# A change to a kernel

A Trainium2 kernel in raw Bass. Each change is traced through the code before it is run; then its result is given, and at the end why.

## The inputs

From the reference program:

~~~python
kernel_name = 'mk_adj_resnorm_d4_adj_r2_ce3f48'
~~~

The reference program's inputs, by name, type and shape:

~~~text
x: float32 [5120, 64]
adj: float32 [5120, 5120]
L0_gnn_W_u: float32 [64, 64]
L0_gnn_diag_u: float32 [2048]
L0_gnn_par_u: float32 [2]
L0_gnn_W_i: float32 [64, 64]
L0_gnn_diag_i: float32 [3072]
L0_gnn_par_i: float32 [2]
L0_gnn_ln_gamma: float32 [64]
L0_gnn_ln_beta: float32 [64]
L2_gnn_W: float32 [128, 64]
L2_gnn_b: float32 [64]
L3_gnn_weight: float32 [4, 64, 64]
L3_gnn_bias: float32 [64]
~~~

## The kernel

This version passes the check below. Parts that the changes do not touch are left out, as marked.

~~~python
from contextlib import ExitStack
import concourse.bass as bass
from concourse import mybir
F32 = mybir.dt.float32
ALU = mybir.AluOpType
ACT = mybir.ActivationFunctionType
AX = mybir.AxisListType
P = 128
LN_EPS = 1e-5
L2_EPS = 1e-12
def build(nc, x, adj, w_u, diag_u, par_u, w_i, diag_i, par_i, gamma, beta, l2_w, l2_b, l3_w, l3_b, out):
    N, F = x.shape
    BLK = 512
    NB = N // BLK
    TB = BLK // P
    NT = N // P
    UB = diag_u.shape[0] // BLK
    UT = UB * TB
    SWEEPS = 6
    HEAD = (0,) + (SWEEPS - 1) * (2,)
# ... lines 21 to 25 left out
    HT = TB // 2
    RING, NAT, NAT_FAR = 12, 6, 2
# ... lines 28 to 32 left out
    at_dram = nc.dram_tensor("a_transposed", [NB, NB, P, TB * BLK], F32, kind="Internal").ap()
    a_blocks = adj.rearrange("(t p) j -> p t j", p=P)
    x_rows = x.rearrange("(t p) f -> p t f", p=P)
    out_rows = out.rearrange("(t p) f -> p t f", p=P)
    ctx = ExitStack()
    with ctx:
        def sb(name, shape, dt=F32):
# ... lines 40 to 45 stand in the diff
        rows = sb("rows", [P, NT, F])
        part = sb("part", [P, N])
        row_part = sb("row_part", [P, NT, NB])
# ... lines 49 to 55 stand in the diff
        mean_var = sb("mean_var", [P, TB, nc.vector.BN_AGGR_DIM])
        row_sum = sb("row_sum", [P, TB])
# ... lines 58 to 72 stand in the diff
        par_prod = sb("par_prod", [P, 2])
        vec = sb("vec", [P, 4, F])
        minus_half = sb("minus_half", [P, TB])
        with nc.sbuf_tensor("nat_far", [P, NAT_FAR, TB, BLK], F32) as nat_far, \
                nc.sbuf_tensor("e", [P, NT, F], F32) as e_rows:
            pass
        vectors = sb("vectors", [P, NT, 2, F])
# ... lines 80 to 86 stand in the diff
        ps_both = ps_u
        ps_last_h = ps_h + [ps_u[1], ps_t[3]]
        ps_own = [ps_h, [ps_u[0], ps_t[2]]]
# ... lines 90 to 99 stand in the diff
        xw_odd = [ps[:, HT * P:HT * P + HT * F].rearrange("p (t f) -> p t f", t=HT) for ps in ps_h]
        consts_loaded = sem("consts_loaded")
        par_loaded = sem("par_loaded")
        weights_loaded = sem("weights_loaded")
        w_i_loaded = sem("w_i_loaded")
        x_loaded = [sem(f"x_loaded{i}") for i in range(NB)]
        ident_ready = sem("ident_ready")
# ... lines 107 to 109 left out
        xt_copied = sem("xt_copied")
        xw_ready = sem("xw_ready")
        xw_used = sem("xw_used")
# ... lines 113 to 129 left out
        own_copied = sem("own_copied")
        kept = sem("kept")
        own_added = sem("own_added")
        last_added = sem("last_added")
        y_added = sem("y_added")
        y_back = sem("y_back")
        y_used = sem("y_used")
        var_ready = sem("var_ready")
        pow_ready = sem("pow_ready")
        rows_ready = sem("rows_ready")
        out_centred = sem("out_centred")
        out_scaled = sem("out_scaled")
# ... lines 142 to 150 stand in the diff
        SPLIT = 4
        blocks = []
        after, mid, ahead = {}, {}, {}
        def then(what, s, r, where=None):
            after.setdefault(len(blocks), []).append((what, s, r))
            if where is not None:
                where.setdefault(len(blocks), []).append((what, s, r))
        for s in range(SWEEPS):
            head = HEAD[s]
            if s == SWEEPS - 1:
                for r in range(head + 1, NB):
                    blocks += [(s, r, q, END) for q in range(r)]
                    then("turn", s, r, mid)
                break
            if s == 0:
                for r in range(NB - 1):
                    blocks += [(s, r, q, BEGIN) for q in range(r + 1)]
                    then("keep", s, r)
                blocks += [(s, NB - 1, q, BEGIN) for q in range(NB - 1)]
            else:
                def diagonal(rows):
                    for r in rows:
                        blocks.append((s, r, r, BEGIN))
                        then("keep", s, r)
                for c in range(head):
                    diagonal([c])
                    blocks += [(s, r, c, BEGIN) for r in range(c + 1, head + 1)]
                    if c == 0 and s == LATE_HEAD:
                        then("turn", s, head, ahead)
                late = [head]
                for r in range(head + 1, NB - 1 if s in SLOW_ENDS else NB):
# ... lines 182 to 186 left out
                    then("turn", s, r, mid)
                    late.append(r)
                if s in SLOW_ENDS:
# ... lines 190 to 194 left out
                    then("turn", s, r, mid)
# ... lines 196 to 199 left out
            after_head = HEAD[s + 1]
# ... lines 201 to 203 left out
            then("keep", s, NB - 1)
            then("turn", s + 1, 0, mid)
            blocks += [(s + 1, r, 0, END) for r in range(1, after_head + 1)]
            blocks += second if s in (0, 1) else []
            for r in range(1, after_head + (0 if s + 1 == LATE_HEAD else 1)):
# ... lines 209 to 215 stand in the diff
                elif r < NB - 2:
                    b = turn_at[s, r + 1] + 3
                elif r == NB - 2:
                    b = turn_at[s, NB - 1]
# ... lines 220 to 232 stand in the diff
        def closes(b):
            return group[b] not in group[b + 1:]
# ... lines 235 to 240 stand in the diff
            return nat_far[:, n % NAT - (NAT - NAT_FAR)] if nat_slot(n) is None else blk[:, nat_slot(n)]
        left_turned = {n % RING: n for n in range(BLOCKS - RING, BLOCKS)}
        left_nat = {nat_slot(n): n for n in range(BLOCKS - NAT, BLOCKS) if nat_slot(n) is not None}
        spans, span_of = [[(i, NB - 1), []] for i in range(NB)], []
        for b, (s, r, q, which) in enumerate(blocks):
            key = at(s, r), at(s, q)
# ... lines 247 to 249 left out
            if found:
                spans[found[-1]][1].append(b)
                span_of.append(found[-1])
            else:
                span_of.append(len(spans))
                spans.append([key, [b]])
# ... lines 256 to 262 stand in the diff
            elif left_turned[slot] < BLOCKS - NB:
                last_use[slot] = left_turned[slot] - BLOCKS
            else:
                last_use[slot] = spans[left_turned[slot] % NB][1][-1]
        loads = []
        load_no = [0] * NB
        for key, its in spans[NB:]:
            slot = min(range(SLOTS + (its[-1] < first_base)), key=lambda n: last_use[n])
            assert last_use[slot] < its[0]
            slot_of.append(slot)
            loads.append((key, slot, last_use[slot]))
            load_no.append(sum(1 for l in loads if l[1] == slot))
# ... lines 275 to 277 left out
        def half(k):
            return slice(k % 2 * F, (k % 2 + 1) * F)
        def y_parts(s, r):
            return slice(0, P) if s == SWEEPS - 1 or r <= HEAD[s] else half(s - 1)
        @block.sync
        def _(sp):
            for n in range(BLOCKS):
# ... lines 285 to 289 left out
                if n == 0:
                    for c in range(TB - 1):
                        sp.dma_start(nat(0)[:, c, :], a_blocks[:, c, 0:BLK]).then_inc(quarter_loaded[c], 16)
                    sp.dma_start(nat(0)[:, TB - 1, :], a_blocks[:, TB - 1, 0:BLK]).then_inc(nat_loaded[0], 16)
                else:
                    sp.dma_start(nat(n), a_blocks[:, i * TB:(i + 1) * TB, j * BLK:(j + 1) * BLK])\
                        .then_inc(nat_loaded[n % NAT], 16)
                if n < NB:
                    tiles = slice(n * TB, (n + 1) * TB)
                    sp.dma_start(rows[:, tiles, :], x_rows[:, tiles, :]).then_inc(x_loaded[n], 16)
# ... lines 300 to 320 left out
            for r in range(NB):
# ... lines 322 to 325 left out
                i = at(SWEEPS - 1, r)
                sp.dma_start(out_rows[:, i * TB:(i + 1) * TB, :], rows[:, i * TB:(i + 1) * TB, :])\
# ... lines 328 to 330 left out
        def _(pool):
            nc.gpsimd.memset(ident[:, :], 0.0).then_inc(ident_ready, 1)
            pool.wait_ge(ident_ready, 1)
            nc.gpsimd.affine_select(out=ident[:, :], in_=ident[:, :], compare_op=ALU.not_equal, fill=1.0,
                                    base=0, pattern=[[-1, P]], channel_multiplier=1).then_inc(ident_ready, 1)
# ... lines 336 to 340 left out
        def _(act):
            def const(dst, src, loaded=consts_loaded):
                act.dma_start(dst, src).then_inc(loaded, 16)
            const(diag_flat[0:UT, :], diag_u.rearrange("(t p) -> t p", p=P))
            const(diag_flat[UT:NT, :], diag_i.rearrange("(t p) -> t p", p=P))
            for h in range(2):
                const(w0[half(h), 0, :], w_u)
            const(par[:, 0, :], par_u.partition_broadcast(P), par_loaded)
            const(par[:, 1, :], par_i.partition_broadcast(P), par_loaded)
            act.wait_ge(ident_ready, 2)
            nc.scalar.activation(first_copy[:, :], ident[:, 0:1], ACT.Copy)
# ... lines 352 to 370 stand in the diff
                act.dma_start(at_dram[i, j], blk[:, n % RING].rearrange("p t n -> p (t n)"))\
                    .then_inc(at_stored[n % RING], 16)
            def n_stored(n):
                return max(0, n + 1 - max(0, LATE - n // NB))
            for n in range(BLOCKS):
# ... lines 376 to 378 left out
                for t in range(TB):
                    act.wait_ge(turned, TB * n + t + 1)
                    nc.scalar.activation(blk[:, n % RING, t, :], ps_t[t][:, :], ACT.Copy)\
# ... lines 382 to 387 left out
                    store(n)
                if n == 0:
                    for h in range(2):
                        const(w0[half(h), 1, :], w_i, w_i_loaded)
# ... lines 392 to 405 stand in the diff
                i = at(SWEEPS - 1, r)
                act.wait_ge(out_centred, r + 1)
                act.wait_ge(pow_ready, N_ROOTS - NB + r + 1)
                for t in range(TB):
                    mm = nc.scalar.activation(rows[:, i * TB + t, :], out_rows_centred[r % 2][:, t, :], ACT.Copy,
                                              scale=power_out[:, t:t + 1])
# ... lines 412 to 432 stand in the diff
            def turn_diag():
                pe.wait_ge(consts_loaded, 16 * N_CONSTS)
                pe.matmul(diag_in, diag_flat[:, :], ident[0:NT, 0:NT], start=True, stop=True)\
                    .then_inc(diag_turned, 1)
            def turn_x_in(i):
                pe.wait_ge(x_loaded[i], 16)
                if i > 1:
                    pe.wait_ge(xw_used, i - 1)
                for u in range(HT):
                    mm = pe.transpose(ps_h[i % 2][:, u * P:(u + 1) * P],
                                      rows[:, i * TB + 2 * u:i * TB + 2 * u + 2, :].rearrange("p t f -> p (t f)"),
                                      ident[:, :])
                mm.then_inc(xt_ready, 1)
            def times_w(i):
                pe.wait_ge(xt_copied, i + 1)
                if i > 0:
                    pe.wait_ge(xw_used, i)
                pe.wait_ge(w_i_loaded if i >= UB else consts_loaded, 32 if i >= UB else 16 * N_CONSTS)
                for t in range(TB):
                    xw_t = (xw_even if t % 2 == 0 else xw_odd[i % 2])[:, t // 2, :]
                    mm = pe.matmul(xw_t, x_in_turned[i % 2][half(t), t // 2 * P:(t // 2 + 1) * P],
                                   w0[half(t), int(i >= UB), :], start=True, stop=True)
                mm.then_inc(xw_ready, 1)
            def turn_block(n):
                pe.wait_ge(nat_loaded[n % NAT], 16 * (n // NAT + 1))
                for t in range(TB):
                    if n > 0:
                        pe.wait_ge(at_evacuated, TB * (n - 1) + t + 1)
                    for c in range(TB):
                        mm = pe.transpose(ps_t[t][:, c * P:(c + 1) * P], nat(n)[:, c, t * P:(t + 1) * P],
                                          ident[:, :])
                    mm.then_inc(turned, 1)
            def turn_first():
                for c in range(TB):
# ... lines 467 to 470 left out
                    for t in range(TB):
                        mm = pe.transpose(ps_t[t][:, c * P:(c + 1) * P], nat(0)[:, c, t * P:(t + 1) * P], ident[:, :])
                        if c == TB - 1:
                            mm.then_inc(turned, 1)
            def u_part(n):
# ... lines 476 to 481 left out
                for c in range(TB):
                    mm = pe.matmul(ps_u[j % 2][half(c), :], e_rows[:, i * TB + c, :], nat(n)[:, c, :],
                                   start=i == 0 and c < 2, stop=i == NB - 1 and c >= TB - 2)
                mm.then_inc(u_added, 1)
            def u_turn_back(j):
                pe.wait_ge(u_copied, j + 1)
                for t in range(TB):
                    mm = pe.transpose(ps_u[j % 2][:, t * P:(t + 1) * P], u_turned[:, t * P:(t + 1) * P], ident[:, :])
                mm.then_inc(u_back, 1)
            def h_part(n):
# ... lines 492 to 495 left out
                for t in range(TB):
                    mm = pe.matmul(ps_h[n % 2][half(t), :], u_rows[:, t, :], blk[:, n % RING, t, :],
                                   start=t < 2, stop=t >= TB - 2)
                mm.then_inc(multiplied, 1)
            for k in range(16):
                pe.transpose(ps_h[1][:, k % TB * P:(k % TB + 1) * P], ident[:, :], ident[:, :])
# ... lines 502 to 512 left out
            for p in range(COLUMN, BLOCKS // 2):
# ... lines 514 to 518 left out
                    turn_block(2 * p)
                turn_block(2 * p + 1)
                if p == BLOCKS // 2 - 1:
                    u_turn_back(NB - 1)
# ... lines 523 to 531 stand in the diff
                    pe.wait_ge(y_added, (NB - 1) * (s - 1) + r)
# ... lines 533 to 574 stand in the diff
                s, r, q, which = blocks[b]
                if load_no[span_of[b]] > 0:
                    pe.wait_ge(raw_loaded[slot_of[span_of[b]]], 16 * load_no[span_of[b]])
                if which != BEGIN:
                    pe.wait_ge(rows_ready, NB * s - q)
                if which in (BOTH, BEGIN):
                    pe.wait_ge(rows_ready, NB * s + q + 1)
# ... lines 582 to 591 stand in the diff
                    if r == 2 and s - 1 in SLOW_ENDS:
                        pe.wait_ge(last_added, SLOW_ENDS.index(s - 1) + 1)
                    ps, pr = (s, r - 2) if r > 2 else (s - 1, NB - (2 if r == 2 else 1))
                    if ps > 0:
                        pe.wait_ge(y_added, (NB - 1) * (ps - 1) + pr)
                        if n_kept(ps, pr) > 0:
                            pe.wait_ge(kept, n_kept(ps, pr))
                    elif r == 2:
                        pe.wait_ge(own_copied, NB - 1)
                if which == BEGIN:
                    bank = ps_own[s == 0][r % 2]
                else:
                    bank = ps_both[(r + 1) % 2 if which == LAST else r % 2]
                tiles = raw(slot_of[span_of[b]])
                for t in range(TB):
                    if t == HT:
                        for what, s_then, r_then in mid.get(b, ()):
                            DO[what](s_then, r_then)
                    vs = vectors[:, at(s, q) * TB + t]
                    first, last = start and t == 0, stop and t == TB - 1
                    if which == BOTH:
                        left, acc = vs.rearrange("p h f -> p (h f)"), bank[:, :]
                    else:
                        k = s if which == BEGIN else s - 1
                        left = vs[:, k % 2, :]
                        acc = bank[half(t), :]
                        first, last = start and t < 2, stop and t >= TB - 2
                    mm = pe.matmul(acc, left, tiles[:, t, :], start=first, stop=last)
                mm.then_inc(block_done, 1)
            def last_h_part(e):
# ... lines 622 to 625 left out
                for t in range(TB):
                    mm = pe.matmul(ps_last_h[e % len(ps_last_h)][half(t), :], u_last[:, t, :],
                                   blk[:, (BLOCKS - 1 - e) % RING, t, :],
                                   start=t < 2, stop=t >= TB - 2)
                mm.then_inc(last_h_done, 1)
# ... lines 631 to 634 left out
            for e in range(NB):
                i = NB - 1 - e
                pe.wait_ge(hy_ready, e + 1)
                if e > 1:
                    pe.wait_ge(y_used, e - 1)
                for t in range(TB):
                    mm = pe.transpose(ps_t[e % 2][:, t * P:(t + 1) * P],
                                      part[:, i * BLK + t * P:i * BLK + (t + 1) * P], ident[:, :])
                mm.then_inc(y_back, 1)
# ... lines 644 to 648 left out
                multiply_block(b)
            for what, s, r in mid.get(len(blocks), ()):
                DO[what](s, r)
        @block.vector
# ... lines 653 to 660 stand in the diff
                dve.wait_ge(xt_ready, i + 1)
                if i > 1:
                    dve.wait_ge(xw_ready, i - 1)
                V.tensor_copy(x_in_turned[i % 2], ps_h[i % 2][:, 0:HT * P]).then_inc(xt_copied, 1)
            def make_e(i):
                tiles = slice(i * TB, (i + 1) * TB)
                dve.wait_ge(xw_ready, i + 1)
                diag_i = diag[:, tiles].rearrange("p (t k) -> p k t", k=2)
                for k in range(2):
                    V.tensor_tensor(by_pairs(ta)[:, k], (xw_even, xw_odd[i % 2])[k],
                                    diag_i[:, k].unsqueeze(2).broadcast_to([P, HT, F]), ALU.mult)
                dve.drain().then_inc(xw_used, 1)
                V.tensor_tensor(e_rows[:, tiles, :], rows[:, tiles, :], ta[:, :, :], ALU.add).then_inc(e_ready, 1)
                dve.drain()
            def add_h(n):
                cols = slice(n % NB * BLK, (n % NB + 1) * BLK)
                dve.wait_ge(multiplied, n + 1)
                if n < NB:
                    V.tensor_copy(part[:, cols], ps_h[n % 2][:, :]).then_inc(h_added, 1)
                else:
                    V.tensor_tensor(part[:, cols], part[:, cols], ps_h[n % 2][:, :], ALU.add)\
                        .then_inc(h_added, 1)
            def copy_u(j):
                dve.wait_ge(u_added, NB * (j + 1))
                V.tensor_copy(u_turned[:, :], ps_u[j % 2][:, :]).then_inc(u_copied, 1)
            def copy_u_rows(j):
                dve.wait_ge(u_back, j + 1)
                V.reduce_sum((u_rows if j < NB - 1 else u_last)[:, :, :], back_halves[j % 2], AX.X).then_inc(u_ready, 1)
            def sum_rows(n):
                j, i = divmod(n, NB)
                dve.wait_ge(nat_loaded[n % NAT], 16 * (n // NAT + 1))
                V.reduce_sum(row_part[:, i * TB:(i + 1) * TB, j], nat(n), AX.X).then_inc(nat_summed, 1)
            def double_x(i):
                dve.wait_ge(weights_loaded, 16 * N_WEIGHTS)
                x_i = rows[:, i * TB:(i + 1) * TB, :]
                V.scalar_tensor_tensor(out=x_i, in0=x_i, scalar=2.0,
                                       in1=vec[:, 1, :].unsqueeze(1).broadcast_to([P, TB, F]),
                                       op0=ALU.mult, op1=ALU.add)
            copy_x_in(0)
            dve.wait_ge(par_loaded, 32)
            V.tensor_tensor(par_prod[:, :], par[:, :, 0], par[:, :, 1], ALU.mult)
            dve.drain()
            dve.wait_ge(diag_turned, 1)
            V.tensor_scalar(diag[:, 0:UT], diag_in[:, 0:UT], par_prod[:, 0:1], None, ALU.mult)
            V.tensor_scalar(diag[:, UT:NT], diag_in[:, UT:NT], par_prod[:, 1:2], None, ALU.mult)
            dve.drain()
# ... lines 707 to 729 left out
            dve.drain()
            roots = [0]
            def ask_root():
                dve.drain().then_inc(var_ready, 1)
                roots[0] += 1
                return roots[0]
            def over_rows(v):
                return v.unsqueeze(2).broadcast_to([P, TB, F])
            def vec_rows(k):
                return vec[:, k, :].unsqueeze(1).broadcast_to([P, TB, F])
            def rows_of(t, i):
                return t[:, i * TB:(i + 1) * TB]
            def vectors_of(k, i):
                return rows_of(vectors, i)[:, :, k % 2, :]
            def moments(src):
                for t in range(TB):
                    V.bn_stats(stats[:, t, :], src[:, t, :])
                dve.drain()
                for t in range(TB):
                    V.bn_aggr(mean_var[:, t, :], stats[:, t, :])
                dve.drain()
            def norm(src, dst, meanwhile=None):
                moments(src)
                V.tensor_scalar(power_in[:, :], mean_var[:, :, 1], LN_EPS, None, ALU.add)
                asked = ask_root()
                V.tensor_tensor(centred[:, :, :], src[:, :, :], over_rows(mean_var[:, :, 0]), ALU.subtract)
                dve.drain()
# ... lines 757 to 759 left out
                V.tensor_tensor(dst, centred[:, :, :], over_rows(power_out[:, :]), ALU.mult)
            def times_plus(dst, left, by_row, right):
                for t in range(TB):
                    V.scalar_tensor_tensor(out=dst[:, t, :], in0=left[:, t, :], scalar=by_row[:, t:t + 1],
                                           in1=right[:, t, :], op0=ALU.mult, op1=ALU.add)
            def end_l0(i, n, meanwhile=None, soon=None):
                x_i = rows_of(rows, i)
                dve.wait_ge(y_back, n + 1)
                V.reduce_sum(ta[:, :, :], y_halves[n % 2], AX.X)
                dve.drain().then_inc(y_used, 1)
                moments(ta)
                V.tensor_scalar(power_in[:, :], mean_var[:, :, 1], LN_EPS, None, ALU.add)
                asked = ask_root()
                for t in range(TB):
                    V.scalar_tensor_tensor(out=tb_[:, t, :], in0=ta[:, t, :], scalar=mean_var[:, t, 0:1],
                                           in1=vec[:, 0, :], op0=ALU.subtract, op1=ALU.mult)
                dve.drain()
                dve.wait_ge(pow_ready, asked)
                times_plus(ta, tb_, power_out, x_i)
                dve.drain()
                norm(ta, vectors_of(0, i), meanwhile)
                dve.drain().then_inc(rows_ready, 1)
            def end_l1(i, n, meanwhile=None, soon=None):
                x_i = vectors_of(0, i)
                V.tensor_scalar(tb_[:, :, :], x_i, 0.9, 1.0, ALU.mult, ALU.add)
                dve.wait_ge(y_back, n + 1)
                V.reduce_sum(tc[:, :, :], y_halves[n % 2], AX.X)
                dve.drain().then_inc(y_used, 1)
                V.scalar_tensor_tensor(out=ta[:, :, :], in0=tc[:, :, :], scalar=0.01, in1=x_i,
                                       op0=ALU.mult, op1=ALU.mult)
                dve.drain()
                V.reduce_sum(row_sum[:, :], ta[:, :, :], AX.X)
                dve.drain()
                V.tensor_tensor(ta[:, :, :], tb_[:, :, :], over_rows(row_sum[:, :]), ALU.subtract)
                dve.drain()
                if soon is not None:
# ... lines 796 to 816 stand in the diff
                dve.drain()
                V.reduce_sum(row_sum[:, :], ta[:, :, :], AX.X)
                dve.drain()
                V.tensor_scalar(power_in[:, :], row_sum[:, :], L2_EPS * L2_EPS, None, ALU.max)
                asked = ask_root()
                V.tensor_scalar(tc[:, :, :], tb_[:, :, :], 0.0, None, ALU.max)
                dve.drain()
                if soon is not None:
                    soon()
                if meanwhile is not None:
                    meanwhile()
                dve.wait_ge(pow_ready, asked)
                times_plus(tb_, tc, power_out, x_i)
# ... lines 830 to 863 stand in the diff
                    norm(ta, rows_of(rows, i), meanwhile)
                    dve.drain().then_inc(out_ready, 1)
                    return
                r = n - NB * (SWEEPS - 1)
                moments(ta)
                if r > 0:
                    dve.wait_ge(out_scaled, r)
                V.tensor_scalar(power_in[:, :], mean_var[:, :, 1], LN_EPS, None, ALU.add)
                ask_root()
                V.tensor_tensor(out_rows_centred[r % 2][:, :, :], ta[:, :, :], over_rows(mean_var[:, :, 0]), ALU.subtract)
                dve.drain().then_inc(out_centred, 1)
            ENDS = (None, end_l1, end_l2, end_t1, end_t2, end_l3)
            def add_last_h(e):
                cols = slice((NB - 1 - e) * BLK, (NB - e) * BLK)
                dve.wait_ge(last_h_done, e + 1)
                V.tensor_tensor(part[:, cols], part[:, cols], ps_last_h[e % len(ps_last_h)][:, :], ALU.add)
                dve.drain().then_inc(hy_ready, 1)
            def add_ahead(e):
                for k in range(1 if e == 0 else e + 2, min(e + 3, NB)):
                    add_last_h(k)
            add_last_h(0)
# ... lines 885 to 894 stand in the diff
            V.reciprocal(inv_deg[:, :], inv_deg[:, :])
# ... lines 896 to 917 stand in the diff
            def keep_both(s, r):
                cols, parts = slice(at(s, r) * BLK, (at(s, r) + 1) * BLK), half(s)
                dve.wait_ge(y_back, NB * s + r + 1)
# ... lines 921 to 940 stand in the diff
                            for k in early:
                                add_y(s, k)
                        if (s, r) in both_at:
                            add_last(s, r)
# ... lines 945 to 949 left out
                        elif r == 0 and s == SWEEPS - 1:
                            first_rows()
                            ENDS[s](i, n)
                        elif s == SWEEPS - 1 and r == 2:
# ... lines 954 to 959 left out
                        if (s, r) in in_both:
# ... lines 961 to 963 left out
def kernel(**inputs):
# ... lines 965 to 969 left out
    for name in _INS:
        a = np.ascontiguousarray(inputs[name])
        arrays[f"in_{name}"] = a
        args.append(nc.dram_tensor(f"in_{name}", a.shape, mybir.dt.from_np(a.dtype), kind="ExternalInput").ap())
# ... lines 974 to 977 left out
~~~

## The check

Each version is built for the chip and then run in the instruction-level simulator with its race detector on. The run must end, and the outputs must be finite and agree with the reference within bounds. A version can fail by a data race, a semaphore race, a deadlock, NaN or inf, wrong values, a read of memory that it has not written, or a refusal by the build. The simulator fills memory that was never written with NaN and refuses most reads of bytes that still belong to an earlier tile. The race detector takes semaphore waits and drains, with what follows from them, as order. Queue order serves between TensorE's matmuls and transposes, except in the row-tile case below; on another engine it does not order a compute instruction's write after an earlier compute instruction's read, whatever the distance. It also counts as data races, when nothing orders them, two engines on one PSUM bank and 32-partition quadrant, reads included; two matmuls from different row tiles of one tiling mode into one bank and quadrant; and two Pool instructions in which different Q7 cores both read or both write the same 16 partitions, the cores being counted from each operand's start partition. A wait on an engine's compute instruction covers its earlier compute instructions. Most reads of SBUF or PSUM bytes last written under another tensor's name are refused, padding included.

## Change 1, to the kernel above

~~~diff
--- before.py
+++ after.py
@@ -40,6 +40,8 @@
             return ctx.enter_context(nc.sbuf_tensor(name, shape, dt))
         def pb(name):
             return ctx.enter_context(nc.psum_tensor(name, [P, BLK], F32))
+        def two_banks(name):
+            return ctx.enter_context(nc.psum_tensor(name, [P, 2 * BLK], F32))
         def sem(name):
             return ctx.enter_context(nc.semaphore(name))
         blk = sb("blk", [P, SLOTS, TB, BLK])
@@ -49,7 +51,6 @@
         inv_deg = sb("inv_deg", [P, NT])
         u_rows = sb("u_rows", [P, TB, F])
         u_turned = sb("u_turned", [P, BLK])
-        x_turned = u_turned[0:F, :]
         ta, tb_, tc, centred = (sb(f"temp{k}", [P, TB, F]) for k in range(4))
         out_rows_centred = [centred, tb_]
         stats = sb("stats", [P, TB, nc.vector.BN_STATS_DIM])
@@ -58,15 +59,13 @@
         power_in = sb("power_in", [P, TB])
         power_out = sb("power_out", [P, TB])
         ident = sb("ident", [P, P])
-        ident2 = sb("ident2", [P, F])
         w0 = sb("w0", [P, 2, F])
         first_copy = sb("first_copy", [P, 1])
-        w2x = sb("w2x", [P, 2, F])
-        w3x = sb("w3x", [P, 3, F])
         x_close = sb("x_close", [P, TB, F])
         u_last = x_close
-        twice = sb("twice", [P, 2, F])
-        wide = sb("wide", [P, 2, 2, F])
+        turn2 = sb("turn2", [P, 2, F])
+        turn3 = sb("turn3", [P, 3, F])
+        w3_copy = sb("w3_copy", [P, F])
         diag_flat = sb("diag_flat", [NT, P])
         diag = sb("diag", [P, NT])
         par = sb("par", [P, 2, 2])
@@ -80,7 +79,8 @@
         with nc.sbuf_tensor("early_blk", [P, TB, BLK], F32) as early_blk:
             pass
         base = sb("base", [P, NT, F])
-        ps_t = [pb(f"ps_turn{k}") for k in range(TB)]
+        ps_pair = [two_banks(f"ps_turn{k}") for k in range(2)]
+        ps_t = [ps_pair[k // 2][:, k % 2 * BLK:(k % 2 + 1) * BLK] for k in range(TB)]
         ps_u = [pb(f"ps_u{k}") for k in range(2)]
         ps_h = [pb(f"ps_h{k}") for k in range(2)]
         back_halves = [ps[:, :].rearrange("p (t h f) -> p t f h", t=TB, h=2) for ps in ps_u]
@@ -90,10 +90,9 @@
         yw = [[ps_t[n][:, :].rearrange("p (t k f) -> p t k f", t=TB, k=2)[:, :, k, :] for k in range(2)]
               for n in range(2)]
         yw_wide = [ps_t[n][:, :].rearrange("p (t g) -> p t g", t=TB) for n in range(2)]
+        yw_three = [ps_pair[n][:, :].rearrange("p (t g) -> p t g", t=TB) for n in range(2)]
         y_halves = [ps_t[n][:, :].rearrange("p (t h f) -> p t f h", t=TB, h=2) for n in range(2)]
         ps_xt = ps_t[3]
-        xw = [ps_t[2][:, 0:HT * P].rearrange("p (t f) -> p t f", t=HT),
-              ps_t[3][:, HT * P:TB * P].rearrange("p (t f) -> p t f", t=HT)]
         x_in_turned = [u_turned[:, 0:HT * P], part[:, 0:HT * P]]
         diag_in = ps_u[0][:, 0:NT]
         xw_even = ps_u[1][:, 0:HT * F].rearrange("p (t f) -> p t f", t=HT)
@@ -142,9 +141,9 @@
         out_ready = sem("out_ready")
         stored = sem("stored")
         block = ctx.enter_context(nc.Block())
-        N_CONSTS, N_WEIGHTS = 4, 22
+        N_CONSTS, N_WEIGHTS = 4, 12
         N_ROOTS = 6 * NB
-        BASES = (1, 2)
+        MERGED = (1, 2)
         def at(s, r):
             return NB - 1 - r if s % 2 == 0 else r
         BOTH, END, BEGIN, LAST = range(4)
@@ -209,7 +208,7 @@
                 then("turn", s + 1, r, ahead if s + 1 < SWEEPS - 1 else mid)
         both_at = {(s, r): b for b, events in after.items() for what, s, r in events if what == "both"}
         turn_at = {(s, r): b for b, events in after.items() for what, s, r in events if what == "turn"}
-        for s in BASES:
+        for s in MERGED:
             for r in range(NB):
                 if r < 4:
                     b = turn_at[s, 4] + 1 + 2 * r
@@ -220,13 +219,7 @@
                 else:
                     b = turn_at[s + 1, 0] - 1
                 mid.setdefault(b, []).append(("turn_x", s, r))
-                mid.setdefault(b + 1, []).insert(0, ("times_x", s, r))
                 after.setdefault(b, []).append(("copy_x", s, r))
-                events = after.setdefault(b + 1, [])
-                if ("turn", s + 1, 0) in events:
-                    events.insert(events.index(("turn", s + 1, 0)), ("base", s, r))
-                else:
-                    events.append(("base", s, r))
         group = [(("both", "both", "own", "last")[which], s, r) for s, r, q, which in blocks]
         def opens(b):
             return group[b] not in group[:b]
@@ -235,6 +228,12 @@
         in_both = [(s, r) for s in range(1, SWEEPS - 1) for r in range(HEAD[s] + 1, NB)]
         def n_kept(s, r):
             return sum(k <= (s, r) for k in in_both)
+        copied = [(s, r) for s in range(SWEEPS - 1) for r in range(NB) if s not in MERGED or (s, r) not in in_both]
+        added = [(s, r) for s in range(SWEEPS - 1) for r in range(NB) if s in MERGED or (s, r) in in_both]
+        def n_copied(s, r):
+            return sum(k <= (s, r) for k in copied)
+        def n_added(s, r):
+            return sum(k <= (s, r) for k in added)
         def nat_slot(n):
             return RING + n % NAT if n % NAT < NAT - NAT_FAR else None
         def nat(n):
@@ -256,7 +255,7 @@
         slot_of = [(BLOCKS - NB + i) % RING for i in range(NB)]
         last_use = [0] * (SLOTS + 1)
         last_use[BASE_SLOT] = -BLOCKS
-        first_base = min(b for b, events in after.items() for what, s, r in events if what == "base")
+        first_base = turn_at[3, 0]
         for slot in range(SLOTS):
             if slot in left_nat:
                 last_use[slot] = left_nat[slot] - 2 * BLOCKS
@@ -352,19 +351,17 @@
             def load_rows_of_l0():
                 for k, v in enumerate((gamma, beta, l2_b, l3_b)):
                     const(vec[:, k, :], v.partition_broadcast(P), weights_loaded)
-            def load_x_weights():
-                for h in range(2):
-                    const(w2x[half(h), 0, :], l2_w[0:F, :], weights_loaded)
-                    const(w2x[half(h), 1, :], l2_w[F:2 * F, :], weights_loaded)
-                    const(w3x[half(h), 0, :], l3_w[0], weights_loaded)
-                    const(w3x[half(h), 1, :], l3_w[3], weights_loaded)
-                    const(w3x[half(h), 2, :], l3_w[2], weights_loaded)
             def load_turn_weights():
-                for h in range(2):
-                    const(twice[half(h), 0, :], l2_w[F:2 * F, :], weights_loaded)
-                    const(twice[half(h), 1, :], l3_w[3], weights_loaded)
-                    for k in range(2):
-                        const(wide[half(h), k, 1, :], l3_w[k + 1], weights_loaded)
+                y2, x2 = half(1), half(0)
+                const(turn2[y2, 0, :], l2_w[F:2 * F, :], weights_loaded)
+                const(turn2[x2, 0, :], l2_w[F:2 * F, :], weights_loaded)
+                const(turn2[x2, 1, :], l2_w[0:F, :], weights_loaded)
+                y3, x3 = half(2), half(3)
+                const(turn3[y3, 0, :], l3_w[3], weights_loaded)
+                const(turn3[x3, 0, :], l3_w[2], weights_loaded)
+                const(turn3[x3, 1, :], l3_w[1], weights_loaded)
+                const(turn3[x3, 2, :], l3_w[0], weights_loaded)
+                const(w3_copy[x3, :], l3_w[3], weights_loaded)
             def store(n):
                 j, i = divmod(n, NB)
                 act.wait_ge(at_evacuated, TB * (n + 1))
@@ -392,14 +389,12 @@
                 if n == NB + 1:
                     load_rows_of_l0()
                 if n == NB + 5:
-                    load_x_weights()
-                if n == NB + 9:
                     load_turn_weights()
             def keep_own(b, s, r):
                 act.wait_ge(block_done, b)
                 act.wait_ge(y_back, NB * s + r + 1)
                 i = at(s, r)
-                parts = half(s - 1) if (s, r) in in_both else slice(0, P)
+                parts = half(s) if s in MERGED else half(s - 1) if (s, r) in in_both else slice(0, P)
                 nc.scalar.activation(part[parts, i * BLK:(i + 1) * BLK], ps_own[s == 0][r % 2][parts, :],
                                      ACT.Copy).then_inc(own_copied, 1)
             def scale_out(r):
@@ -412,21 +407,22 @@
                 mm.then_inc(out_scaled, 1)
             for b in sorted(after):
                 for what, s, r in after[b]:
-                    if what == "keep":
+                    if what == "keep" and (s, r) in copied:
                         keep_own(b, s, r)
                     if what == "turn" and s == SWEEPS - 1 and r < NB - 1:
                         scale_out(r)
                     if what == "copy_x":
-                        m = NB * (s - BASES[0]) + r
+                        i = at(s, r)
                         act.wait_ge(rows_ready, NB * s + r + 1)
-                        nc.scalar.activation(x_close[:, :, :],
-                                             vectors[:, at(s, r) * TB:(at(s, r) + 1) * TB, s % 2, :],
+                        nc.scalar.activation(x_close[:, :, :], vectors[:, i * TB:(i + 1) * TB, s % 2, :],
                                              ACT.Copy).then_inc(x_closed, 1)
-                        if m > 0:
-                            act.wait_ge(xw_ready, NB * s + r)
                         act.wait_ge(xt_ready, NB * s + r + 1)
-                        nc.scalar.activation(u_turned[:, 0:HT * P], ps_xt[:, 0:HT * P], ACT.Copy)\
-                            .then_inc(xt_copied, 1)
+                        x_in_part = part[half(s + 1), i * BLK:(i + 1) * BLK].rearrange("f (u k p) -> f k u p", k=2, p=P)
+                        for k in range(2):
+                            mm = nc.scalar.activation(x_in_part[:, k],
+                                                      ps_xt[half(k), 0:HT * P].rearrange("f (u p) -> f u p", u=HT),
+                                                      ACT.Copy)
+                        mm.then_inc(xt_copied, 1)
         @block.tensor
         def _(pe):
             pe.wait_ge(ident_ready, 2)
@@ -523,9 +519,7 @@
                 h_part(2 * p - NB)
                 h_part(2 * p + 1 - NB)
             pe.wait_ge(u_ready, NB)
-            as_it_is = ident2[:, :]
-            TURN = (None, as_it_is, twice[:, 0, :], wide[:, 0].rearrange("p k f -> p (k f)"),
-                    wide[:, 1].rearrange("p k f -> p (k f)"), None)
+            TURN = {2: turn2[:, :, :].rearrange("p k f -> p (k f)"), 3: turn3[:, :, :].rearrange("p k f -> p (k f)")}
             def turn(s, r):
                 i, n = at(s, r), NB * s + r
                 if r > 0:
@@ -533,42 +527,35 @@
                     if r == NB - 1 and s in SLOW_ENDS:
                         pe.wait_ge(last_added, SLOW_ENDS.index(s) + 1)
                 else:
-                    pe.wait_ge(own_copied, NB * s)
-                    if n_kept(s - 1, NB - 1) > 0:
-                        pe.wait_ge(own_added, n_kept(s - 1, NB - 1))
-                pe.wait_ge(y_used, n - 1)
-                if s in (1, SWEEPS - 1):
+                    pe.wait_ge(own_copied, n_copied(s - 1, NB - 1))
+                    if n_added(s - 1, NB - 1) > 0:
+                        pe.wait_ge(own_added, n_added(s - 1, NB - 1))
+                    if s - 1 in MERGED:
+                        pe.wait_ge(xt_copied, NB * s)
+                pe.wait_ge(y_used, n if s == 3 and r == 0 else n - 1)
+                if s not in TURN:
                     for t in range(TB):
                         mm = pe.transpose(ps_t[n % 2][:, t * P:(t + 1) * P],
                                           part[:, i * BLK + t * P:i * BLK + (t + 1) * P], ident[:, :])
                     mm.then_inc(y_back, 1)
                     return
-                dst = yw_wide[n % 2] if s in (3, 4) else yw[n % 2][0]
+                dst = yw_three[n % 2][:, :, 0:3 * F] if s == 3 else yw_wide[n % 2]
                 for t in range(TB):
                     mm = pe.matmul(dst[:, t, :], part[:, i * BLK + t * P:i * BLK + (t + 1) * P],
                                    TURN[s], start=True, stop=True)
                 mm.then_inc(y_back, 1)
             def turn_x(s, r):
-                m = NB * (s - BASES[0]) + r
+                m = NB * (s - MERGED[0]) + r
                 pe.wait_ge(x_closed, m + 1)
                 if m > 0:
                     pe.wait_ge(xt_copied, NB * s + r)
-                    pe.wait_ge(xw_used, NB * s + r)
                 else:
                     pe.wait_ge(own_copied, NB)
                 for u in range(HT):
                     mm = pe.transpose(ps_xt[:, u * P:(u + 1) * P],
                                       x_close[:, 2 * u:2 * u + 2, :].rearrange("p t f -> p (t f)"), ident[:, :])
                 mm.then_inc(xt_ready, 1)
-            def times_x(s, r):
-                pe.wait_ge(xt_copied, NB * s + r + 1)
-                weights = (w2x if s == 1 else w3x)[:, 0:2, :].rearrange("p k f -> p (k f)")
-                for t in range(TB):
-                    mm = pe.matmul(xw[t % 2][:, t // 2, :],
-                                   u_turned[half(t), t // 2 * P:(t // 2 + 1) * P],
-                                   weights[half(t)], start=True, stop=True)
-                mm.then_inc(xw_ready, 1)
-            DO = {"turn": turn, "turn_x": turn_x, "times_x": times_x}
+            DO = {"turn": turn, "turn_x": turn_x}
             def multiply_block(b):
                 for what, s, r in ahead.get(b, ()):
                     DO[what](s, r)
@@ -582,10 +569,10 @@
                 start, stop = opens(b), closes(b)
                 if start and group[b][0] == "own":
                     if NB * s + r > 1:
-                        pe.wait_ge(own_copied, NB * s + r - 1)
-                        n_added = n_kept(s, r - 2) if r > 1 else n_kept(s - 1, NB - 2 + r)
-                        if n_added > 0:
-                            pe.wait_ge(own_added, n_added)
+                        before = (s, r - 2) if r > 1 else (s - 1, NB - 2 + r)
+                        pe.wait_ge(own_copied, n_copied(*before))
+                        if n_added(*before) > 0:
+                            pe.wait_ge(own_added, n_added(*before))
                 elif start and which == LAST:
                     pe.wait_ge(kept, n_kept(s, r - 1))
                 elif start:
@@ -653,8 +640,8 @@
         def _(dve):
             V = nc.vector
             V.memset(minus_half[:, :], -0.5)
-            dve.wait_ge(ident_ready, 2)
-            V.tensor_tensor(ident2[:, :], ident[:, 0:F], ident[:, F:P], ALU.add)
+            V.memset(turn2[half(1), 1, :], 0.0)
+            V.memset(turn3[half(2), 1:3, :], 0.0)
             def by_pairs(t):
                 return t[:, :, :].rearrange("p (t k) f -> p k t f", k=2)
             def copy_x_in(i):
@@ -796,21 +783,12 @@
                     soon()
                 norm(ta, vectors_of(1, i), meanwhile)
                 dve.drain().then_inc(rows_ready, 1)
-            def base_l2(i, n):
-                dve.wait_ge(xw_ready, n + 1)
-                deg_i = rows_of(inv_deg, i).rearrange("p (t k) -> p k t", k=2)
-                for k in range(2):
-                    V.tensor_tensor(by_pairs(ta)[:, k], xw[k][:, :, F:2 * F],
-                                    deg_i[:, k].unsqueeze(2).broadcast_to([P, HT, F]), ALU.mult)
-                    V.tensor_tensor(by_pairs(tb_)[:, k], xw[k][:, :, 0:F],
-                                    vec[:, 2, :].unsqueeze(1).broadcast_to([P, HT, F]), ALU.add)
-                dve.drain().then_inc(xw_used, 1)
-                V.tensor_tensor(rows_of(base, i), ta[:, :, :], tb_[:, :, :], ALU.add)
-                dve.drain()
             def end_l2(i, n, meanwhile=None, soon=None, at_last=None):
                 x_i = vectors_of(1, i)
                 dve.wait_ge(y_back, n + 1)
-                times_plus(tb_, yw[n % 2][0], rows_of(inv_deg, i), rows_of(base, i))
+                V.tensor_tensor(tc[:, :, :], yw[n % 2][1], vec_rows(2), ALU.add)
+                dve.drain()
+                times_plus(tb_, yw[n % 2][0], rows_of(inv_deg, i), tc)
                 dve.drain().then_inc(y_used, 1)
                 V.scalar_tensor_tensor(out=ta[:, :, :], in0=tb_[:, :, :], scalar=0.0, in1=tb_[:, :, :],
                                        op0=ALU.max, op1=ALU.mult)
@@ -830,34 +808,23 @@
                 dve.drain()
                 norm(tb_, vectors_of(2, i), at_last)
                 dve.drain().then_inc(rows_ready, 1)
-            def base_l3(i, n):
-                dve.wait_ge(xw_ready, n + 1)
-                for k in range(2):
-                    V.tensor_tensor(by_pairs(ta)[:, k], xw[k][:, :, 0:F],
-                                    vec[:, 3, :].unsqueeze(1).broadcast_to([P, HT, F]), ALU.add)
-                    V.tensor_copy(by_pairs(rows_of(rows, i))[:, k], xw[k][:, :, F:2 * F])
-                dve.drain().then_inc(xw_used, 1)
-                V.tensor_tensor(rows_of(base, i), ta[:, :, :], vectors_of(2, i), ALU.add)
-                dve.drain()
             def end_t1(i, n, meanwhile=None, soon=None):
+                V.tensor_tensor(ta[:, :, :], vectors_of(2, i), vec_rows(3), ALU.add)
                 dve.wait_ge(y_back, n + 1)
-                V.tensor_copy(vectors_of(3, i), yw[n % 2][0]).then_inc(rows_ready, 1)
-                V.tensor_tensor(rows_of(base, i), yw[n % 2][1], rows_of(base, i), ALU.add)
+                V.tensor_copy(vectors_of(3, i), yw_three[n % 2][:, :, 0:F]).then_inc(rows_ready, 1)
+                V.tensor_copy(rows_of(base, i), yw_three[n % 2][:, :, F:2 * F])
+                V.tensor_tensor(rows_of(rows, i), yw_three[n % 2][:, :, 2 * F:3 * F], ta[:, :, :], ALU.add)
                 dve.drain().then_inc(y_used, 1)
             def end_t2(i, n, meanwhile=None, soon=None):
-                total = rows_of(base, i)
                 dve.wait_ge(y_back, n + 1)
-                V.scalar_tensor_tensor(out=vectors_of(4, i), in0=yw[n % 2][0], scalar=2.0, in1=rows_of(rows, i),
-                                       op0=ALU.mult, op1=ALU.subtract).then_inc(rows_ready, 1)
-                V.scalar_tensor_tensor(out=total, in0=yw[n % 2][1], scalar=2.0, in1=total,
-                                       op0=ALU.mult, op1=ALU.add)
+                V.reduce_sum(tc[:, :, :], y_halves[n % 2], AX.X)
                 dve.drain().then_inc(y_used, 1)
+                V.tensor_tensor(vectors_of(4, i), tc[:, :, :], rows_of(base, i), ALU.add).then_inc(rows_ready, 1)
             def end_l3(i, n, meanwhile=None, soon=None):
                 dve.wait_ge(y_back, n + 1)
                 V.reduce_sum(tc[:, :, :], y_halves[n % 2], AX.X)
                 dve.drain().then_inc(y_used, 1)
-                V.scalar_tensor_tensor(out=ta[:, :, :], in0=tc[:, :, :], scalar=2.0, in1=rows_of(base, i),
-                                       op0=ALU.mult, op1=ALU.add)
+                V.tensor_tensor(ta[:, :, :], tc[:, :, :], rows_of(rows, i), ALU.add)
                 dve.drain()
                 if n == NB * SWEEPS - 1:
                     dve.wait_ge(out_scaled, NB - 1)
@@ -885,10 +852,13 @@
             for e in range(NB):
                 end_l0(NB - 1 - e, e, lambda: add_ahead(e))
             V.reduce_sum(inv_deg[:, :], row_part[:, :, :], AX.X)
-            V.tensor_tensor(w3x[:, 0, :], w3x[:, 0, :], w3x[:, 2, :], ALU.subtract)
-            V.tensor_tensor(wide[:, 0, 1, :], wide[:, 0, 1, :], twice[:, 1, :], ALU.subtract)
-            V.tensor_copy(wide[:, 0, 0, :], ident2[:, :])
-            V.tensor_copy(wide[:, 1, 0, :], twice[:, 1, :])
+            y3, x3 = half(2), half(3)
+            V.tensor_scalar(turn3[y3, 0, :], turn3[y3, 0, :], 4.0, None, ALU.mult)
+            V.tensor_tensor(turn3[x3, 2, :], turn3[x3, 2, :], turn3[x3, 0, :], ALU.subtract)
+            V.scalar_tensor_tensor(out=turn3[x3, 1, :], in0=w3_copy[x3, :], scalar=-3.0, in1=turn3[x3, 1, :],
+                                   op0=ALU.mult, op1=ALU.add)
+            dve.drain()
+            V.tensor_scalar(turn3[x3, 0, :], turn3[x3, 0, :], 2.0, None, ALU.mult)
             dve.drain()
             V.tensor_scalar(inv_deg[:, :], inv_deg[:, :], 1.0, 1.0, ALU.add, ALU.max)
             dve.drain()
@@ -896,22 +866,33 @@
             dve.drain()
             head_at = {(s, r): b + 1 for b, (s, r, q, which) in enumerate(blocks)
                        if which == END and r <= HEAD[s] and closes(b)}
+            def add_halves(dst, cols, bank, k):
+                V.tensor_tensor(dst[half(k), cols], dst[half(k), cols], bank[half(k), :], ALU.add)
+                dve.drain()
+                return V.tensor_tensor(dst[half(k), cols], dst[half(k), cols], bank[half(k + 1), :], ALU.add)
             def add_y(s, r):
                 i = at(s, r)
                 if r <= HEAD[s]:
                     dve.wait_ge(block_done, head_at[s, r])
                 else:
                     dve.wait_ge(block_done, both_at[s, r] if (s, r) in both_at else turn_at[s, r])
-                dve.wait_ge(own_copied, NB * s - r)
-                if n_kept(s - 1, NB - 1 - r) > 0:
-                    dve.wait_ge(own_added, n_kept(s - 1, NB - 1 - r))
-                cols, parts = slice(i * BLK, (i + 1) * BLK), y_parts(s, r)
+                dve.wait_ge(own_copied, n_copied(s - 1, NB - 1 - r))
+                if n_added(s - 1, NB - 1 - r) > 0:
+                    dve.wait_ge(own_added, n_added(s - 1, NB - 1 - r))
+                cols = slice(i * BLK, (i + 1) * BLK)
+                if s - 1 in MERGED and r <= HEAD[s]:
+                    add_halves(part, cols, ps_both[r % 2], s - 1).then_inc(y_added, 1)
+                    return
+                parts = y_parts(s, r)
                 V.tensor_tensor(part[parts, cols], part[parts, cols], ps_both[r % 2][parts, :], ALU.add)\
                     .then_inc(y_added, 1)
             def add_last(s, r):
                 cols = slice(at(s, r) * BLK, (at(s, r) + 1) * BLK)
                 dve.wait_ge(y_added, (NB - 1) * (s - 1) + r)
                 dve.wait_ge(block_done, turn_at[s, r])
+                if s - 1 in MERGED:
+                    add_halves(part, cols, ps_both[(r + 1) % 2], s - 1).then_inc(last_added, 1)
+                    return
                 V.tensor_tensor(part[:, cols], part[:, cols], ps_both[(r + 1) % 2][:, :], ALU.add)\
                     .then_inc(last_added, 1)
             keep_at = {(s, r): b for b, events in after.items() for what, s, r in events if what == "keep"}
@@ -921,20 +902,26 @@
                 V.tensor_copy(part[parts, cols], ps_both[r % 2][parts, :]).then_inc(kept, 1)
             def add_own(s, r):
                 cols, parts = slice(at(s, r) * BLK, (at(s, r) + 1) * BLK), half(s)
+                if (s, r) in copied and s in MERGED:
+                    dve.wait_ge(own_copied, n_copied(s, r))
+                    V.tensor_tensor(part[parts, cols], part[parts, cols], ps_own[0][r % 2][half(s + 1), :], ALU.add)\
+                        .then_inc(own_added, 1)
+                    return
                 dve.wait_ge(kept, n_kept(s, r))
                 dve.wait_ge(block_done, keep_at[s, r])
+                if s in MERGED:
+                    add_halves(part, cols, ps_own[0][r % 2], s).then_inc(own_added, 1)
+                    return
                 V.tensor_tensor(part[parts, cols], part[parts, cols], ps_own[0][r % 2][parts, :], ALU.add)\
                     .then_inc(own_added, 1)
             done_early = [(SWEEPS - 1, 3)]
             for b in sorted(after):
                 for what, s, r in after[b]:
                     i, n = at(s, r), NB * s + r
-                    if what == "keep" and (s, r) in in_both:
+                    if what == "keep" and (s, r) in added:
                         add_own(s, r)
                     if what == "both":
                         add_y(s, r)
-                    if what == "base":
-                        (base_l2 if s == 1 else base_l3)(i, n)
                     if what == "turn":
                         early = range(1, HEAD[s] + 1)
                         def first_rows():
~~~

### Trace

1. The hunks in order.
 - `two_banks` adds a [P, 2*BLK] PSUM helper.
 - `x_turned`, `ident2`, `w2x`, `w3x`, `twice`, `wide` go; `turn2`, `turn3`, `w3_copy` come.
 - `ps_t` becomes four halves of two `ps_pair` tensors; `yw_three` is added and `xw` removed.
 - `N_WEIGHTS` goes 22 to 12; `BASES` becomes `MERGED`.
 - The `times_x` and `base` events go; `copied`, `added`, `n_copied`, `n_added` come; `first_base = turn_at[3, 0]`.
 - The weight DMAs, `keep_own` halves, and `copy_x` (now into `part`) change.
 - `TURN`, the waits of `turn`, `turn_x`, and the own-bank waits change.
 - DVE memsets, `end_l2`, `end_t1`, `end_t2`, `end_l3`, the weight arithmetic, `add_halves`, `add_y`, `add_last`, `add_own` change.

2. Space and banks. The SBUF names removed hold 64+128+192+128+256 = 768 floats per partition; the new ones hold 128+192+64 = 384. PSUM holds 2 pairs (4 banks), `ps_u` (2) and `ps_h` (2), so 8. `yw_three` has stride 256 per t: t=0 covers 0..191, t=1 256..447, t=2 512..703, t=3 768..959. No matmul crosses column 512. This is legal.

3. Weight semaphore. `load_rows_of_l0` issues 4 DMAs, `turn2` takes 3, `turn3` takes 4, `w3_copy` 1: 12 in all, which matches. The memsets write `turn2[half(1), 1]` and `turn3[half(2), 1:3]`, which no DMA writes, so every byte of both tensors has one writer before the arithmetic. `w3_copy` is read only on `half(3)`, where it is loaded.

4. Algebra. For s=2, `part` holds y in `half(1)` and x in `half(0)`. Column group 0 gives (y+x)·W2b, group 1 gives x·W2a, and `end_l2` forms inv_deg·(y+x)W2b + xW2a + b. For s=3 the groups are 4yW3+2xW2, x(W1-3W3) and x(W0-W2). Two more applications of L give 4L³xW3+2L²xW2+Lx(W1-3W3)+x(W0-W2)+x+b. The old recurrence with T2=2L²-1, T3=4L³-3L gives the same. The doubling of `turn3[x3, 0]` follows the subtraction and a drain. Values agree.

5. Halves of `part`. Do x and y overwrite each other? `copy_x(1, r)` writes `half(2)`=0:64, while sweep 1's own sums go to `half(1)`. `copy_x(2, r)` writes `half(3)`=64:128, sweep 2's sums go to `half(2)`. ACT waits on `rows_ready` for that row, which is after its `y_back`, so the previous transposition has read the columns. `turn(s+1, 0)` waits `xt_copied >= NB*s'` with s'=s+1, i.e. every copy of sweep s. Closed.

6. `add_halves` reads SBUF at `half(k)` and PSUM at `half(k+1)`. Only one input is in SBUF, so the Trainium skill's rule on two SBUF inputs in different quadrants does not apply. The drain between its two adds orders the read-modify-write. In `add_own` for a copied row, `own_copied` orders ACT's bank read before DVE's.

7. PSUM pairs in sweep 3. Even n uses `ps_t[0]` and `ps_t[1]`, odd n uses `ps_t[2]` and `ps_t[3]` (NB taken as even). Could turn(3, 0) overwrite `ps_t[1]`, read by the end of (2, NB-1)? It waits `y_used >= n`, which counts that end. `ps_xt` = `ps_t[3]`: the last `copy_x` is covered by `xt_copied >= 3*NB`. In sweep 4, n=4NB writes `ps_t[0]` after `y_used >= n-1`, so the last even pair is consumed, and n=4NB+1 waits for the last odd one and everything before. Closed.

8. Slot of `base`. It is written first in `end_t1` after `y_back` of turn(3, 0). Spans placed in that slot end below block `turn_at[3, 0]`, which PE has issued before the turn. Closed.

9. DVE temporaries. `end_t1` writes `ta`, reads it, then drains at its end: closed. `end_l2` writes `tc`, drains, reads it, drains: closed. `end_t2` now has:
 `V.reduce_sum(tc[:, :, :], y_halves[n % 2], AX.X)`
 `dve.drain().then_inc(y_used, 1)`
 `V.tensor_tensor(vectors_of(4, i), tc[:, :, :], rows_of(base, i), ALU.add).then_inc(rows_ready, 1)`
 The read of `tc` is the last instruction, with no drain after it. The old `end_t2` used no temporary and drained after its last read. What orders row r's read of `tc` before row r+1's `reduce_sum` into `tc`?

10. The next call starts with `dve.wait_ge(y_back, n + 1)`, so an order could come through PE. For r+1 > 2, turn(4, r+1) needs `y_added` of `add_y(4, r+1)`, which the visible events place after the end of row r, so that wait would cover the earlier DVE read.

11. Rows 1 and 2 differ: `HEAD[4]` is 2, and `early = range(1, HEAD[s] + 1)` makes `first_rows` run `add_y(4, 1)` and `add_y(4, 2)` together, around row 0. So `y_added` for row 2 is raised before `end_t2` of row 1 starts. With n = 4*NB+2, turn(4, 2) waits on:
 - that `y_added`, earlier than row 1's read of `tc`;
 - `pe.wait_ge(y_used, ... n - 1)`, value 4*NB+1, raised by row 0's drain.
 Neither covers row 1's `tensor_tensor`.

12. Does PE wait on `rows_ready` of (4, 1) before turn(4, 2)? Its row's END blocks are `(s + 1, r, 0, END)` and others of the kind, which wait `rows_ready, NB*s - q`: previous-sweep rows only. The turn goes into `ahead`, run at the top of `multiply_block` before that block's own waits. If sweep 4 is `LATE_HEAD`, the turn comes after `diagonal([0])` and the BEGIN blocks with q=0, which wait only for `rows_ready` of (4, 0), and still ahead of block (4, 1, 1). Either way `y_back` of (4, 2) can arrive with row 1's `tensor_tensor` unfinished.

13. Could another DVE instruction between them drain? For s=4, `add_y` is the unmerged branch without a drain; `add_own` applies only to rows above 2, since sweep 4 is not in `MERGED`; `keep_both` likewise. Some dispatch lines are left out, so a drain there cannot be excluded, but none is printed. The check gives no order to a DVE write after an earlier DVE read. The Trainium skill's VectorE page likewise says the automatic per-op DRAIN is not a data-visibility fence. The suspicion stays open as a write-after-read race on `tc` between `end_t2` of rows 1 and 2.

14. Remaining: `end_l3` of (5, 0) also writes `tc`, but turn(5, 0) follows the keep of (4, NB-1), whose block waits for the last `rows_ready` of sweep 4. `end_l3` drains after its read. Closed. The own-bank waits `n_copied(*before)` and `n_added(*before)` count only events of earlier blocks, so no cycle appears.

15. Weighing: arithmetic, counts, banks and slots all close. One fault remains: the undrained read of `tc` at the end of `end_t2`, overwritten by the next row's reduction, with the early head rows giving PE no reason to wait for it. Values would probably be right, but the detector should report it. The forecast is a data race in sweep 4, with the left-out dispatch lines as the main doubt.

Verdict before the run: it fails with a data race (chance of passing: 22 in 100).

### Result

The version failed with a data race.

~~~text
RaceCondition: Single-core race (core 0)
READ(temp0) without proper synchronization with prior op WRITE(temp0) which is DVE instruction #1045, but this READ is only synchronized with DVE instructions through #1044.
Prior Instruction I-10706 : DVE TensorTensor out=[dt.float32@temp0_set:[[256, 128], [1, 256]]] in=[dt.float32@vectors_set:[[5120, 128], [128, 4], [1, 64]], dt.float32@vec_set+192:[[256, 128], [0, 4], [1, 64]]] op=AluOpType.add 
Current Instruction I-10710 : DVE TensorTensor out=[dt.float32@rows_set:[[2560, 128], [1, 256]]] in=[dt.float32@ps_turn0_set+128:[[1024, 128], [256, 4], [1, 64]], dt.float32@temp0_set:[[256, 128], [1, 256]]] op=AluOpType.add 
~~~

## Trying a fix

Step 9 closes `end_t1` by its final drain, but that drain comes after the read. The WRITE is I-10706, DVE instruction #1045: `V.tensor_tensor(ta[:, :, :], vectors_of(2, i), vec_rows(3), ALU.add)`, since `vec_set+192` is `vec_rows(3)`. The READ is I-10710, the add into `rows_set` with `temp0` as second input. Between them stand a `y_back` wait and two copies; PE's turn does not depend on `ta`, so the order reaches only #1044. The change brought in this first line. A repair needs a completion fence between write and read; a drain straight after the write supplies it. The mirrored slip is `end_t2`: its last instruction reads `tc` undrained before the next row's `reduce_sum` overwrites it, likely a second race as step 13 suspects. A closing drain mends it.

~~~diff
--- before.py
+++ after.py
@@ -811,4 +811,5 @@
             def end_t1(i, n, meanwhile=None, soon=None):
                 V.tensor_tensor(ta[:, :, :], vectors_of(2, i), vec_rows(3), ALU.add)
+                dve.drain()
                 dve.wait_ge(y_back, n + 1)
                 V.tensor_copy(vectors_of(3, i), yw_three[n % 2][:, :, 0:F]).then_inc(rows_ready, 1)
@@ -821,4 +822,5 @@
                 dve.drain().then_inc(y_used, 1)
                 V.tensor_tensor(vectors_of(4, i), tc[:, :, :], rows_of(base, i), ALU.add).then_inc(rows_ready, 1)
+                dve.drain()
             def end_l3(i, n, meanwhile=None, soon=None):
                 dve.wait_ge(y_back, n + 1)
~~~

The first drain completes the write of `ta` before its read; the second completes the read of `tc` before any later row reuses it. Neither carries an increment, so no semaphore count, tile or bank changes, and a drain waits only for earlier DVE work, so no cycle appears. The run had reached `end_t1`, so sweeps 4 and 5 may still hide a fault in left-out dispatch lines, or wrong values. The printed algebra and waits there agree. Chance of passing: 84 in 100.

The patched version passed the check.

The pass confirms that the drain after the write of `ta` in `end_t1` cures the reported race; the patched version was not run on a chip. The drain takes back no part of the change. The closing drain in `end_t2` was not tested alone, and its need, called likely, rests partly on left-out lines, so it may be more order than needed.

## Why change 1 failed

The deciding rule is the check's: waits and drains count as order, DVE queue order does not. Before the change `end_t1` used no temporary, so no write and read of one met inside it.

On a chip harm is unlikely. The VectorE page measured stale same-engine reads between consecutive operations, and one intervening DVE operation removed them; here two intervene. That measurement did not cover this exact sequence, and the chip was not run.

The trace in hindsight. The outcome was foretold, but for a cause that the run did not report: the trace blamed `tc` in `end_t2`, in sweep 4, while the message names `temp0`, in sweep 3.

Step 9 is false where it says "`end_t1` writes `ta`, reads it, then drains at its end: closed". Step 15 is false in "One fault remains": the `ta` fault stood as well.

The `tc` suspicion of steps 9 to 13 is neither confirmed nor refuted, since no run tested it alone. It rests on the left-out dispatch lines; step 12 argues it for either value of the unprinted `LATE_HEAD`. The patched version orders that reuse by a drain after the read.

The even NB that step 7 assumes is settled: the message's 2560 floats per partition of `rows` give NT 40 and NB 10.

To carry over. When a vector-engine routine gains a temporary, look for a drain or covering wait between its write and each read of it, and between the last read and the next write. A drain after the read, or a wait on another engine that has no wait covering the write, does not order that read after the write.
